# A change to a kernel

A Trainium2 kernel in Tile for eight cores. Each change is traced through the code before it is run; then its result is given, and at the end why.

## The inputs

From the reference program:

~~~python
kernel_name = 'mk_cond_seq_d2_seqx_r4_c5be8f'
~~~

The reference program's inputs, by name, type and shape, before any split over the cores:

~~~text
x: bfloat16 [64, 64, 256]
cond_256: bfloat16 [64, 64]
L0_cond_norm_w: bfloat16 [256, 64]
L0_cond_up_w: bfloat16 [2048, 256]
L0_cond_down_w: bfloat16 [256, 1024]
L1_cond_Wd: bfloat16 [128, 256]
L1_cond_bd: bfloat16 [128]
L1_cond_Wu: bfloat16 [256, 128]
L1_cond_bu: bfloat16 [256]
L1_cond_Wdd: bfloat16 [32768, 64]
L1_cond_bdd: bfloat16 [32768]
L1_cond_Wdu: bfloat16 [32768, 64]
L1_cond_bdu: bfloat16 [32768]
~~~

## The kernel

This version passes the check below.

~~~python
import concourse.bass as bass
import concourse.tile as tile
from concourse import mybir
from concourse.libnrt import PhysicalAddress, get_dma_mask_from_physical, logical_to_physical_core_id
from concourse.masks import make_identity
AF = mybir.ActivationFunctionType
ALU = mybir.AluOpType
AX = mybir.AxisListType
BF = mybir.dt.bfloat16
F16 = mybir.dt.float16
F32 = mybir.dt.float32
ALL = ("core_a", "core_b", "hbm")
GROUPS = [list(range(8))]
def input_shard_spec():
    return {
        "x": (ALL, None, None),
        "L0_cond_down_w": (None, ALL),
        "L1_cond_Wd": (ALL, None),
        "L1_cond_Wu": (ALL, None),
        "L1_cond_Wdd": (ALL, None),
        "L1_cond_bdd": (ALL,),
        "L1_cond_Wdu": (ALL, None),
        "L1_cond_bdu": (ALL,),
    }
def kernel(tc: tile.TileContext, ins: dict, outs: list) -> None:
    nc = tc.nc
    x = ins["x"]
    cond = ins["cond_256"]
    norm_w = ins["L0_cond_norm_w"]
    up_w = ins["L0_cond_up_w"]
    down_w = ins["L0_cond_down_w"]
    Wd, bd = ins["L1_cond_Wd"], ins["L1_cond_bd"]
    Wu, bu = ins["L1_cond_Wu"], ins["L1_cond_bu"]
    Wdd, bdd = ins["L1_cond_Wdd"], ins["L1_cond_bdd"]
    Wdu, bdu = ins["L1_cond_Wdu"], ins["L1_cond_bdu"]
    out = outs[0]
    E = mybir.EngineType
    with (
        tc.sbuf_pool(name="const", bufs=1) as cp,
        tc.sbuf_pool(name="work", bufs=2) as wp,
        tc.psum_pool(name="ps", bufs=2) as pp,
        tc.manual_schedule(engines={E.PE, E.Activation, E.DVE, E.Pool, E.SP}),
    ):
        asum = cp.tile([128, 1], F32, name="asum")
        asums = cp.tile([128, 8, 1], F32, name="asums")
        dnS = cp.tile([128, 256], BF, name="dnS")
        wdT = cp.tile([128, 8, 256], BF, name="wdT")
        gsrc = [cp.tile([128, 8, 256], BF, name=f"gsrc{w}") for w in range(2)]
        grecv = [cp.tile([128, 8, 256], BF, name=f"grecv{w}") for w in range(2)]
        fin = [cp.tile([128, 256], BF, name=f"fin{t}") for t in range(4)]
        every = [cp.tile([128, 8, 256], BF, name=f"every{t}") for t in range(4)]
        up_sb = [[cp.tile([128, 4, 256], BF, name=f"up_sb{hf}{g}") for g in range(2)] for hf in range(2)]
        upT = [[cp.tile([128, 2, 512], BF, name=f"upT{hf}{g}") for g in range(2)] for hf in range(2)]
        dn_sb = cp.tile([128, 2, 128], BF, name="dn_sb")
        cond2 = cp.tile([64, 2, 64], BF, name="cond2")
        wdd = cp.tile([128, 32, 64], BF, name="wdd")
        x_sb = cp.tile([128, 4, 256], BF, name="x_sb")
        nw = cp.tile([128, 2, 64], BF, name="nw")
        wdu = cp.tile([128, 32, 64], BF, name="wdu")
        wd_n = cp.tile([16, 256], BF, name="wd_n")
        bdd_n = cp.tile([16, 256], BF, name="bdd_n")
        wu_n = cp.tile([32, 128], BF, name="wu_n")
        bdu_n = cp.tile([32, 128], BF, name="bdu_n")
        bd_sb = cp.tile([128, 1], BF, name="bd_sb")
        bu_sb = cp.tile([128, 256], BF, name="bu_sb")
        idb = cp.tile([128, 128], BF, name="idb")
        idf = cp.tile([128, 128], F32, name="idf")
        idh = cp.tile([128, 128], F16, name="idh")
        cTs = cp.tile([128, 64], BF, name="cTs")
        cTu = cp.tile([128, 64], BF, name="cTu")
        ones = cp.tile([128, 128], F32, name="ones")
        mhalf = cp.tile([128, 4], F32, name="mhalf")
        warm = cp.tile([128, 8], F32, name="warm")
        wz = cp.tile([128, 512], BF, name="wz")
        nc.vector.memset(warm[:], 0.0)
        nc.vector.memset(wz[:], 0.0)
        nc.vector.memset(ones[:], 1.0)
        def up_load(hf, g):
            r0 = (1024 if g == 0 else 0) + hf * 512
            nc.sync.dma_start(out=up_sb[hf][g][:], in_=up_w[r0:r0 + 512, :].rearrange("(j p) d -> p j d", p=128))
        up_load(0, 0)
        nc.scalar.dma_start(out=cond2[:], in_=cond[:, :].rearrange("b (o h) -> b o h", o=1).broadcast_to([64, 2, 64]))
        nc.sync.dma_start(out=x_sb[:], in_=x[:, :, :].rearrange("b s d -> (b s) d").rearrange("(t p) d -> p t d", p=128))
        nc.scalar.dma_start(out=nw[:], in_=norm_w[:, :].rearrange("(t p) h -> p t h", p=128))
        nc.scalar.activation(out=warm[:], in_=warm[:], func=AF.Gelu)
        up_load(0, 1)
        nc.sync.dma_start(out=dn_sb[:], in_=down_w[:, :].rearrange("(t p) f -> p t f", p=128))
        up_load(1, 0)
        up_load(1, 1)
        pid = nc.vector.partition_id()
        wps = pp.tile([128, 512], F32, name="wps", tag="gp")
        for i in range(5):
            nc.tensor.matmul(wps[:], lhsT=wz[:, 0:128], rhs=wz[:], start=True, stop=True)
        with tc.collective(
            replica_groups=GROUPS, sems=8,
            shared_outs=[asums[:], wdT[:], grecv[0][:], grecv[1][:]] + [e[:] for e in every],
        ) as cc:
            def gather(i, dst, src):
                cc.remote_dma_broadcast_einops(dst[:], src[:], remote_sem=cc.sems[i], repeat="R p f -> S p R f")
                cc.wait_inc(cc.sems[i], 16, acquire=[dst[:]])
            make_identity(nc, idb[:])
            nc.gpsimd.dma_start(out=bdd_n[:], in_=bdd[:].rearrange("(n d) -> n d", d=256))
            nc.gpsimd.dma_start(out=wd_n[:], in_=Wd[:, :])
            nc.gpsimd.dma_start(out=bdu_n[:], in_=bdu[:].rearrange("(d n) -> d n", n=128))
            nc.gpsimd.dma_start(out=wu_n[:], in_=Wu[:, :])
            nc.gpsimd.dma_start(out=bd_sb[:], in_=bd[:].rearrange("(p o) -> p o", o=1))
            nc.gpsimd.dma_start(out=bu_sb[:], in_=bu[:].rearrange("(o d) -> o d", o=1).broadcast_to([128, 256]))
            nc.gpsimd.memset(mhalf[:], -0.5)
            nc.vector.tensor_copy(out=idh[:], in_=idb[:])
            nc.vector.tensor_copy(out=idf[:], in_=idb[:])
            ups = {}
            def up_t(hf, g):
                ups[hf, g] = tp = pp.tile([128, 2, 4, 128], BF, name="tpu", tag="tr")
                for k in range(2):
                    for j in range(4):
                        nc.tensor.transpose(tp[:, k, j, :], up_sb[hf][g][:, j, k * 128:(k + 1) * 128], idb[:])
            def up_c(hf, g, copy):
                copy(out=upT[hf][g][:], in_=ups[hf, g][:].rearrange("p k j f -> p k (j f)"))
            hT = cp.tile([128, 2, 512], BF, name="hT")
            sc = cp.tile([128, 2, 8], F32, name="sc")
            xps = {}
            def x_t(tt):
                xps[tt] = xp = pp.tile([128, 2, 4, 64], BF, name="xp", tag="vp")
                for dt in range(2):
                    for u in range(2):
                        nc.tensor.transpose(xp[:, dt, 2 * u:2 * u + 2, :].rearrange("p b s -> p (b s)"), x_sb[:, tt * 2 + u, dt * 128:(dt + 1) * 128], idb[:])
            def x_c(tt):
                for dt in range(2):
                    nc.vector.tensor_tensor(
                        out=hT[:, dt, tt * 256:(tt + 1) * 256].rearrange("p (b s) -> p b s", b=4),
                        in0=xps[tt][:, dt, :, :],
                        in1=sc[:, dt, tt * 4:(tt + 1) * 4].rearrange("p (b o) -> p b o", o=1).broadcast_to([128, 4, 64]),
                        op=ALU.mult)
            wT = [cp.tile([128, 2048], BF, name=f"wT{w}") for w in range(2)]
            bases = [cp.tile([128, 32], F32, name=f"base{w}") for w in range(2)]
            base_n = cp.tile([16, 256], F32, name="base_n")
            base_un = cp.tile([32, 128], F32, name="base_un")
            bps, gts, mps, mts = {}, {}, {}, {}
            def base_pool(w):
                dst, bias, wgt = ((base_n, bdd_n, wd_n), (base_un, bdu_n, wu_n))[w]
                nc.gpsimd.tensor_scalar(out=dst[:], in0=bias[:], scalar1=0.1, scalar2=0.0, op0=ALU.mult, op1=ALU.add)
                nc.gpsimd.tensor_tensor(out=dst[:], in0=dst[:], in1=wgt[:], op=ALU.add)
            def base_t(w):
                if w == 0:
                    base_nv = base_n[:].rearrange("n (p t) -> n t p", t=2)
                    bps[0] = pp.tile([128, 2, 16], F32, name="bpd", tag="mm")
                    for t in range(2):
                        nc.tensor.transpose(bps[0][:, t, :], base_nv[:, t, :], idf[:16, :16])
                else:
                    bps[1] = pp.tile([128, 32], F32, name="bpu", tag="mm")
                    nc.tensor.transpose(bps[1][:], base_un[:], idf[:32, :32])
            def base_c(w):
                if w == 0:
                    nc.vector.tensor_copy(out=bases[0][:].rearrange("p (n t) -> p n t", t=2), in_=bps[0][:].rearrange("p t n -> p n t"))
                else:
                    nc.vector.tensor_copy(out=bases[1][:], in_=bps[1][:])
            def gen_t(w, g):
                src = wdd if w == 0 else wdu
                gts[w, g] = tp = pp.tile([128, 8, 128], BF, name="tp", tag="tr")
                for i in range(8):
                    e = g * 8 + i
                    nc.tensor.transpose(tp[:, i, :], src[:, 2 * e:2 * e + 2, :].rearrange("p s h -> p (s h)"), idb[:])
            def gen_tc(w, g, copy):
                tp = gts[w, g]
                if w == 0:
                    copy(out=wT[0][:].rearrange("q (p j) -> q j p", j=16)[:, g * 8:(g + 1) * 8, :], in_=tp[:])
                else:
                    copy(out=wT[1][:, g * 1024:(g + 1) * 1024], in_=tp[:].rearrange("q i p -> q (i p)"))
            def gen_m(w, m):
                mps[w, m] = mp = [pp.tile([128, 8, 64], F32, name="mp", tag="mm") for s in range(2)]
                for i in range(8):
                    e = m * 8 + i
                    for s in range(2):
                        nc.tensor.matmul(mp[s][:, i, :], lhsT=wT[w][s * 64:(s + 1) * 64, e * 128:(e + 1) * 128], rhs=cTs[s * 64:(s + 1) * 64, :], start=True, stop=True)
            def gen_o(w, m, s):
                ks = slice(m * 16 + s, (m + 1) * 16, 2)
                if w == 0:
                    o4 = gsrc[0][:].rearrange("p s (k b) -> p k s b", b=8)[:, ks]
                else:
                    o4 = gsrc[1][:].rearrange("p s (b k) -> p k s b", k=32)[:, ks]
                return o4, bases[w][:, ks].rearrange("p (k s b) -> p k s b", s=1, b=1).broadcast_to([128, 8, 8, 8])
            def gen_a(w, m, s):
                mts[w, m, s] = gt = wp.tile([128, 512], BF, name="gt", tag="gt", bufs=4)
                nc.scalar.copy(out=gt[:], in_=mps[w, m][s][:].rearrange("p k c -> p (k c)"))
            def gen_p(w, m, s):
                o4, bs = gen_o(w, m, s)
                nc.gpsimd.tensor_tensor(out=o4, in0=mts[w, m, s][:].rearrange("p (k s b) -> p k s b", s=8, b=8), in1=bs, op=ALU.add)
            def gen_v(w, m, s):
                o4, bs = gen_o(w, m, s)
                nc.vector.tensor_tensor(out=o4, in0=mps[w, m][s][:].rearrange("p k (s b) -> p k s b", b=8), in1=bs, op=ALU.add)
            def gen_x(w):
                cc.remote_dma_broadcast_einops(grecv[w][:], gsrc[w][:], remote_sem=cc.sems[2 + w], rearrange="R p S f -> S p R f")
                cc.wait_inc(cc.sems[2 + w], 16, acquire=[grecv[w][:]])
            hs, qqs, dqs, x1s, x1bs, qTs, x1Ts, gps, vps, gls, m_, s_, tps, dps, xtps, nps, dTs, upps = ({} for _ in range(18))
            e0 = cp.tile([128, 4], F32, name="e0")
            rm = cp.tile([128, 4], F32, name="rm")
            mw = cp.tile([128, 1], F32, name="mw")
            ss = cp.tile([128, 4], F32, name="ss")
            ms = cp.tile([128, 4], F32, name="ms")
            r = cp.tile([128, 4], F32, name="r")
            def UG(t, hf):
                gps[t, hf] = gp = pp.tile([128, 512], F32, name="gp", tag="gp")
                for k in range(2):
                    nc.tensor.matmul(gp[:], lhsT=hT[:, k, t * 128:(t + 1) * 128], rhs=upT[hf][0][:, k, :], start=(k == 0), stop=(k == 1))
            def UV(t, hf):
                vps[t, hf] = vp = pp.tile([128, 512], F32, name="vp", tag="vp")
                for k in range(2):
                    nc.tensor.matmul(vp[:], lhsT=hT[:, k, t * 128:(t + 1) * 128], rhs=upT[hf][1][:, k, :], start=(k == 0), stop=(k == 1))
            def G(t, hf):
                gls[t, hf] = gl = wp.tile([128, 512], BF, name="gl", tag="gl", bufs=3)
                nc.scalar.activation(out=gl[:], in_=gps[t, hf][:], func=AF.Gelu, scale=r[:, t:t + 1])
            def H(t, hf):
                if hf == 0:
                    hs[t] = wp.tile([128, 1026], BF, name="h", tag="h", bufs=4)
                nc.vector.tensor_tensor(out=hs[t][:, hf * 512:(hf + 1) * 512], in0=vps[t, hf][:], in1=gls[t, hf][:], op=ALU.mult)
            def R(t, hf):
                if hf == 0:
                    nc.vector.tensor_reduce(out=hs[t][:, 1024:1025], in_=hs[t][:, 0:512], axis=AX.X, op=ALU.max, apply_absolute_value=True)
                    return
                am = wp.tile([128, 1], F32, name="am", tag="am")
                nc.vector.tensor_reduce(out=am[:], in_=hs[t][:, 512:1025], axis=AX.X, op=ALU.max, apply_absolute_value=True)
                m_[t] = wp.tile([128, 1], F32, name="m", tag="m", bufs=4)
                nc.vector.tensor_scalar(out=m_[t][:], in0=am[:], scalar1=e0[:, t:t + 1], scalar2=1.0 / 127.0, op0=ALU.max, op1=ALU.mult)
                s_[t] = wp.tile([128, 1], F32, name="s_", tag="s_", bufs=4)
                nc.vector.reciprocal(out=s_[t][:], in_=m_[t][:])
            def QQ(t, eng, u0=0, u1=2):
                if u0 == 0:
                    qqs[t] = wp.tile([128, 1024], F16, name="qq", tag="qq", bufs=3)
                sl = slice(u0 * 512, u1 * 512)
                eng.tensor_scalar(out=qqs[t][:, sl], in0=hs[t][:, sl], scalar1=s_[t][:], scalar2=1536.0, op0=ALU.mult, op1=ALU.add)
            def DQ(t):
                dqs[t] = wp.tile([128, 1], F32, name="dq", tag="dq", bufs=4)
                nc.gpsimd.tensor_tensor(out=dqs[t][:], in0=m_[t][:], in1=rm[:, t:t + 1], op=ALU.mult)
            def Q(t, j0=0, j1=8):
                tps[t, j0] = tp = pp.tile([128, j1 - j0, 128], F16, name="tpq", tag="tr")
                for j in range(j0, j1):
                    nc.tensor.transpose(tp[:, j - j0, :], qqs[t][:, j * 128:(j + 1) * 128], idh[:])
            def QC(t, eng, j0=0, j1=8):
                if j0 == 0:
                    qTs[t] = wp.tile([128, 8, 128], BF, name="qT", tag="qT")
                if eng == "a":
                    nc.scalar.activation(out=qTs[t][:, j0:j1, :], in_=tps[t, j0][:], func=AF.Copy, bias=-1536.0)
                else:
                    nc.vector.tensor_scalar(out=qTs[t][:, j0:j1, :], in0=tps[t, j0][:], scalar1=-1536.0, scalar2=None, op0=ALU.add)
            def D(t, j0=0, j1=8):
                if j0 == 0:
                    dps[t] = pp.tile([128, 256], F32, name="dp", tag="mm")
                for j in range(j0, j1):
                    nc.tensor.matmul(dps[t][:], lhsT=qTs[t][:, j, :], rhs=wdT[:, j, :], start=(j == 0), stop=(j == 7))
            def DX(t):
                x1s[t] = wp.tile([128, 256], BF, name="x1", tag="x1", bufs=4)
                nc.vector.scalar_tensor_tensor(out=x1s[t][:], in0=dps[t][:], scalar=dqs[t][:], in1=x_sb[:, t, :], op0=ALU.mult, op1=ALU.add)
            def XB(t):
                x1bs[t] = wp.tile([128, 256], F32, name="x1b", tag="x1b", bufs=4)
                nc.gpsimd.tensor_tensor(out=x1bs[t][:], in0=x1s[t][:], in1=bu_sb[:], op=ALU.add)
            def X(t):
                xtps[t] = xtp = pp.tile([128, 2, 128], BF, name="xtp", tag="tr")
                x1v = x1s[t][:].rearrange("q (p t) -> q t p", t=2)
                for dt in range(2):
                    nc.tensor.transpose(xtp[:, dt, :], x1v[:, dt, :], idb[:])
            def XC(t, copy):
                x1Ts[t] = wp.tile([128, 2, 128], BF, name="x1T", tag="x1T")
                copy(out=x1Ts[t][:], in_=xtps[t][:])
            def N(t):
                nps[t] = np_ = pp.tile([128, 128], F32, name="np_", tag="mm")
                for b in range(2):
                    bb = t * 2 + b
                    for dt in range(2):
                        nc.tensor.matmul(
                            np_[:, b * 64:(b + 1) * 64],
                            lhsT=grecv[0][:].rearrange("p r (n t b) -> p (r n) t b", b=8, t=2)[:, :, dt, bb],
                            rhs=x1Ts[t][:, dt, b * 64:(b + 1) * 64], start=(dt == 0), stop=(dt == 1))
            def NC(t):
                dTs[t] = wp.tile([128, 128], BF, name="dT", tag="dT", bufs=4)
                nc.scalar.activation(out=dTs[t][:], in_=nps[t][:], func=AF.Relu, bias=bd_sb[:])
            def P(t):
                upps[t] = upp = pp.tile([128, 256], F32, name="upp", tag="mm")
                for b in range(2):
                    bb = t * 2 + b
                    nc.tensor.matmul(upp[b * 64:(b + 1) * 64, :].rearrange("p (r k) -> p r k", r=8), lhsT=dTs[t][:, b * 64:(b + 1) * 64], rhs=grecv[1][:].rearrange("p r (b k) -> p r b k", b=8)[:, :, bb, :], start=True, stop=True)
            def F(t):
                nc.vector.tensor_tensor(out=fin[t][:], in0=upps[t][:], in1=x1bs[t][:], op=ALU.add)
            def S(t):
                ofl = out[:, :, :].rearrange("b s d -> (b s) d").rearrange("(r t p) d -> t p r d", r=8, t=4)
                for arm in tc.SwitchCoreId([E.Pool, E.SP], n=128):
                    rank = arm.logical % 8
                    root = arm.logical - rank
                    phys = [logical_to_physical_core_id(root + q, arm.node_id_4) for q in range(8)]
                    to = PhysicalAddress.from_phys(phys[0], node_id=arm.node_id_4)
                    masks = [get_dma_mask_from_physical(p, phys[0]) for p in phys]
                    cc.remote_dma(every[t][:, rank, :], fin[t][:], remote_sem=cc.sems[4 + t], pid=to.pnc, routing_id=to.rid, dma_engine_mask=masks[rank])
                    if rank == 0:
                        cc.wait_inc(cc.sems[4 + t], sum(m.bit_count() for m in masks), acquire=[every[t][:]])
                        nc.sync.dma_start(out=ofl[t], in_=every[t][:])
            acopy, vcopy = nc.scalar.copy, nc.vector.tensor_copy
            def square(t, eng):
                junk = wp.tile([128, 256], BF, name="junk", tag="junk", bufs=4)
                if eng == "a":
                    nc.scalar.activation(out=junk[:], in_=x_sb[:, t, :], func=AF.Square, accum_out=ss[:, t:t + 1])
                else:
                    nc.vector.tensor_tensor_reduce(out=junk[:], in0=x_sb[:, t, :], in1=x_sb[:, t, :], scale=1.0, scalar=0.0, op0=ALU.mult, op1=ALU.add, accum_out=ss[:, t:t + 1])
            up_t(0, 0)
            up_c(0, 0, vcopy)
            square(0, "a")
            square(1, "a")
            square(3, "a")
            ctp = pp.tile([128, 64], BF, name="ctp", tag="mm")
            nc.tensor.transpose(ctp[:], cond2[:].rearrange("b j h -> b (j h)"), idb[:64, :64])
            nwp = pp.tile([128, 128], BF, name="nwp", tag="mm")
            nc.tensor.transpose(nwp[:], nw[:].rearrange("p t h -> p (t h)"), idb[:])
            nc.vector.tensor_copy(out=cTu[:], in_=ctp[:])
            nwT = cp.tile([128, 128], BF, name="nwT")
            nc.vector.tensor_copy(out=nwT[:], in_=nwp[:])
            square(2, "v")
            x_t(0)
            scps = [pp.tile([128, 64], F32, name="scp", tag="mm") for dt in range(2)]
            for dt in range(2):
                nc.tensor.matmul(scps[dt][:], lhsT=nwT[dt * 64:(dt + 1) * 64, :], rhs=cTu[dt * 64:(dt + 1) * 64, :], start=True, stop=True)
            for dt in range(2):
                nc.vector.tensor_scalar(out=sc[:, dt, :], in0=scps[dt][:, bass.ds(pid * 8, 8)], scalar1=1.0, scalar2=None, op0=ALU.add)
            nc.vector.tensor_scalar(out=ms[:], in0=ss[:], scalar1=1.0 / 256, scalar2=1e-6, op0=ALU.mult, op1=ALU.add)
            x_c(0)
            junk2 = cp.tile([128, 256], BF, name="junk2")
            nc.scalar.activation(out=junk2[:], in_=dn_sb[:].rearrange("p t f -> p (t f)"), func=AF.Abs, accum_out=asum[:])
            gather(0, asums, asum)
            nc.gpsimd.tensor_tensor(out=r[:], in0=ms[:], in1=mhalf[:], op=ALU.pow)
            nc.scalar.dma_start(out=wdd[:], in_=Wdd[:, :].rearrange("(p j) h -> p j h", j=32))
            nc.scalar.dma_start(out=wdu[:, 0:16, :], in_=Wdu[0:2048, :].rearrange("(d p) h -> p d h", p=128))
            up_t(0, 1)
            up_c(0, 1, vcopy)
            x_t(1)
            tpd = pp.tile([128, 256], BF, name="tpd", tag="mm")
            for dt in range(2):
                nc.tensor.transpose(tpd[:, dt * 128:(dt + 1) * 128], dn_sb[:, dt, :], idb[:])
            dnT = cp.tile([128, 256], BF, name="dnT")
            nc.vector.tensor_copy(out=dnT[:], in_=tpd[:])
            nc.vector.tensor_scalar(out=cTs[:], in0=cTu[:], scalar1=0.1, scalar2=None, op0=ALU.mult)
            UG(0, 0)
            G(0, 0)
            smp = pp.tile([128, 8], F32, name="smp", tag="mm")
            nc.tensor.matmul(smp[:], lhsT=ones[:], rhs=asums[:].rearrange("p r o -> p (r o)"), start=True, stop=True)
            sms = cp.tile([128, 1], F32, name="sms")
            nc.vector.tensor_reduce(out=sms[:], in_=smp[:], axis=AX.X, op=ALU.add)
            ir = cp.tile([128, 4], F32, name="ir")
            nc.vector.reciprocal(out=ir[:], in_=r[:])
            nc.vector.tensor_scalar(out=mw[:], in0=sms[:], scalar1=1.0 / (256 * 1024), scalar2=1e-5, op0=ALU.mult, op1=ALU.max)
            nc.vector.tensor_scalar(out=e0[:], in0=ir[:], scalar1=1e-5, scalar2=None, op0=ALU.mult)
            sw = cp.tile([128, 1], F32, name="sw")
            nc.vector.reciprocal(out=sw[:], in_=mw[:])
            nc.vector.tensor_scalar(out=rm[:], in0=r[:], scalar1=mw[:], scalar2=None, op0=ALU.mult)
            tq = cp.tile([128, 256], BF, name="tq")
            nc.vector.tensor_scalar(out=tq[:], in0=dnT[:], scalar1=sw[:], scalar2=192.0, op0=ALU.mult, op1=ALU.add)
            tq2 = cp.tile([128, 256], BF, name="tq2")
            nc.vector.tensor_scalar(out=tq2[:], in0=tq[:], scalar1=193.0, scalar2=191.0, op0=ALU.min, op1=ALU.max)
            nc.vector.tensor_scalar(out=dnS[:], in0=tq2[:], scalar1=-192.0, scalar2=None, op0=ALU.add)
            nc.vector.memset(wdu[:, 16, 0:2], 0.0)
            base_pool(0)
            gather(1, wdT, dnS)
            nc.sync.dma_start(out=wdu[:, 16:32, :], in_=Wdu[2048:4096, :].rearrange("(d p) h -> p d h", p=128))
            base_pool(1)
            up_t(1, 0)
            up_c(1, 0, acopy)
            UV(0, 0)
            H(0, 0)
            up_t(1, 1)
            up_c(1, 1, vcopy)
            x_c(1)
            UG(0, 1)
            G(0, 1)
            UV(0, 1)
            H(0, 1)
            base_t(0)
            base_c(0)
            gen_t(0, 0)
            gen_tc(0, 0, acopy)
            R(0, 0)
            gen_t(0, 1)
            gen_tc(0, 1, acopy)
            R(0, 1)
            QQ(0, nc.gpsimd)
            DQ(0)
            UG(1, 0)
            UV(1, 0)
            G(1, 0)
            H(1, 0)
            R(1, 0)
            gen_m(0, 0)
            gen_a(0, 0, 0)
            gen_a(0, 0, 1)
            gen_p(0, 0, 0)
            gen_p(0, 0, 1)
            UG(1, 1)
            UV(1, 1)
            G(1, 1)
            H(1, 1)
            gen_m(0, 1)
            gen_a(0, 1, 0)
            gen_a(0, 1, 1)
            gen_p(0, 1, 0)
            gen_p(0, 1, 1)
            gen_x(0)
            R(1, 1)
            Q(0)
            QC(0, "a")
            QQ(1, nc.gpsimd)
            DQ(1)
            UG(2, 0)
            UV(2, 0)
            G(2, 0)
            H(2, 0)
            R(2, 0)
            base_t(1)
            base_c(1)
            gen_t(1, 0)
            gen_tc(1, 0, acopy)
            UG(2, 1)
            UV(2, 1)
            G(2, 1)
            H(2, 1)
            gen_t(1, 1)
            gen_tc(1, 1, acopy)
            R(2, 1)
            D(0)
            DX(0)
            XB(0)
            UG(3, 0)
            UV(3, 0)
            G(3, 0)
            H(3, 0)
            R(3, 0)
            gen_m(1, 0)
            gen_a(1, 0, 0)
            gen_a(1, 0, 1)
            gen_p(1, 0, 0)
            gen_p(1, 0, 1)
            Q(1)
            QC(1, "a")
            UG(3, 1)
            UV(3, 1)
            G(3, 1)
            gen_m(1, 1)
            gen_a(1, 1, 0)
            gen_a(1, 1, 1)
            gen_p(1, 1, 0)
            gen_p(1, 1, 1)
            gen_x(1)
            QQ(2, nc.gpsimd)
            DQ(2)
            H(3, 1)
            R(3, 1)
            QQ(3, nc.vector, 0, 1)
            QQ(3, nc.vector, 1, 2)
            DQ(3)
            X(0)
            XC(0, acopy)
            D(1)
            DX(1)
            XB(1)
            N(0)
            NC(0)
            Q(2)
            QC(2, "a")
            X(1)
            XC(1, acopy)
            P(0)
            F(0)
            S(0)
            Q(3, 0, 4)
            QC(3, "a", 0, 4)
            D(2)
            DX(2)
            XB(2)
            Q(3, 4, 8)
            QC(3, "v", 4, 8)
            N(1)
            NC(1)
            D(3, 0, 4)
            X(2)
            XC(2, acopy)
            D(3, 4, 8)
            DX(3)
            P(1)
            F(1)
            S(1)
            N(2)
            NC(2)
            XB(3)
            X(3)
            XC(3, vcopy)
            P(2)
            F(2)
            S(2)
            N(3)
            NC(3)
            P(3)
            F(3)
            S(3)
~~~

## The check

Each version is built for the chip and then run in the instruction-level simulator with its race detector on. The run must end, and the outputs must be finite and agree with the reference within bounds. A version can fail by a data race, a semaphore race, a deadlock, NaN or inf, wrong values, a read of memory that it has not written, or a refusal by the build. The simulator fills memory that was never written with NaN and refuses most reads of bytes that still belong to an earlier tile. Tile gives a tile its slot at its first write; tiles of one tag take their slots in the order in which the code first writes them, while other ready work may be reordered; a deadlock over slots is found when the kernel is built. The race detector takes semaphore waits and drains, with what follows from them, as order. Queue order serves between TensorE's matmuls and transposes, except in the row-tile case below; on another engine it does not order a compute instruction's write after an earlier compute instruction's read, whatever the distance. It also counts as data races, when nothing orders them, two engines on one PSUM bank and 32-partition quadrant, reads included; two matmuls from different row tiles of one tiling mode into one bank and quadrant; and two Pool instructions in which different Q7 cores both read or both write the same 16 partitions, the cores being counted from each operand's start partition. A wait on an engine's compute instruction covers its earlier compute instructions. Most reads of SBUF or PSUM bytes last written under another tensor's name are refused, padding included.

## Change 1, to the kernel above

~~~diff
--- before.py
+++ after.py
@@ -174,10 +174,7 @@
                         nc.tensor.matmul(mp[s][:, i, :], lhsT=wT[w][s * 64:(s + 1) * 64, e * 128:(e + 1) * 128], rhs=cTs[s * 64:(s + 1) * 64, :], start=True, stop=True)
             def gen_o(w, m, s):
                 ks = slice(m * 16 + s, (m + 1) * 16, 2)
-                if w == 0:
-                    o4 = gsrc[0][:].rearrange("p s (k b) -> p k s b", b=8)[:, ks]
-                else:
-                    o4 = gsrc[1][:].rearrange("p s (b k) -> p k s b", k=32)[:, ks]
+                o4 = gsrc[w][:].rearrange("p s (k b) -> p k s b", b=8)[:, ks]
                 return o4, bases[w][:, ks].rearrange("p (k s b) -> p k s b", s=1, b=1).broadcast_to([128, 8, 8, 8])
             def gen_a(w, m, s):
                 mts[w, m, s] = gt = wp.tile([128, 512], BF, name="gt", tag="gt", bufs=4)
@@ -277,7 +274,7 @@
                 upps[t] = upp = pp.tile([128, 256], F32, name="upp", tag="mm")
                 for b in range(2):
                     bb = t * 2 + b
-                    nc.tensor.matmul(upp[b * 64:(b + 1) * 64, :].rearrange("p (r k) -> p r k", r=8), lhsT=dTs[t][:, b * 64:(b + 1) * 64], rhs=grecv[1][:].rearrange("p r (b k) -> p r b k", b=8)[:, :, bb, :], start=True, stop=True)
+                    nc.tensor.matmul(upp[b * 64:(b + 1) * 64, :].rearrange("p (r k) -> p r k", r=8), lhsT=dTs[t][:, b * 64:(b + 1) * 64], rhs=grecv[1][:].rearrange("p r (k b) -> p r k b", b=8)[:, :, :, bb], start=True, stop=True)
             def F(t):
                 nc.vector.tensor_tensor(out=fin[t][:], in0=upps[t][:], in1=x1bs[t][:], op=ALU.add)
             def S(t):
@@ -328,7 +325,6 @@
             nc.scalar.dma_start(out=wdu[:, 0:16, :], in_=Wdu[0:2048, :].rearrange("(d p) h -> p d h", p=128))
             up_t(0, 1)
             up_c(0, 1, vcopy)
-            x_t(1)
             tpd = pp.tile([128, 256], BF, name="tpd", tag="mm")
             for dt in range(2):
                 nc.tensor.transpose(tpd[:, dt * 128:(dt + 1) * 128], dn_sb[:, dt, :], idb[:])
@@ -361,44 +357,47 @@
             up_t(1, 0)
             up_c(1, 0, acopy)
             UV(0, 0)
-            H(0, 0)
             up_t(1, 1)
             up_c(1, 1, vcopy)
-            x_c(1)
+            H(0, 0)
             UG(0, 1)
             G(0, 1)
             UV(0, 1)
             H(0, 1)
+            x_t(1)
             base_t(0)
             base_c(0)
             gen_t(0, 0)
             gen_tc(0, 0, acopy)
+            x_c(1)
             R(0, 0)
             gen_t(0, 1)
-            gen_tc(0, 1, acopy)
             R(0, 1)
             QQ(0, nc.gpsimd)
             DQ(0)
             UG(1, 0)
             UV(1, 0)
             G(1, 0)
+            gen_tc(0, 1, acopy)
             H(1, 0)
-            R(1, 0)
             gen_m(0, 0)
-            gen_a(0, 0, 0)
+            gen_v(0, 0, 0)
             gen_a(0, 0, 1)
-            gen_p(0, 0, 0)
             gen_p(0, 0, 1)
             UG(1, 1)
             UV(1, 1)
             G(1, 1)
-            H(1, 1)
             gen_m(0, 1)
-            gen_a(0, 1, 0)
+            gen_v(0, 1, 0)
             gen_a(0, 1, 1)
-            gen_p(0, 1, 0)
             gen_p(0, 1, 1)
             gen_x(0)
+            H(1, 1)
+            R(1, 0)
+            base_t(1)
+            base_c(1)
+            gen_t(1, 0)
+            gen_tc(1, 0, acopy)
             R(1, 1)
             Q(0)
             QC(0, "a")
@@ -408,70 +407,64 @@
             UV(2, 0)
             G(2, 0)
             H(2, 0)
-            R(2, 0)
-            base_t(1)
-            base_c(1)
-            gen_t(1, 0)
-            gen_tc(1, 0, acopy)
+            gen_t(1, 1)
+            gen_tc(1, 1, acopy)
+            D(0)
+            DX(0)
+            gen_m(1, 0)
+            gen_v(1, 0, 0)
+            gen_a(1, 0, 1)
+            gen_p(1, 0, 1)
             UG(2, 1)
             UV(2, 1)
             G(2, 1)
+            gen_m(1, 1)
+            gen_v(1, 1, 0)
+            gen_a(1, 1, 1)
+            gen_p(1, 1, 1)
+            gen_x(1)
             H(2, 1)
-            gen_t(1, 1)
-            gen_tc(1, 1, acopy)
-            R(2, 1)
-            D(0)
-            DX(0)
             XB(0)
+            R(2, 0)
             UG(3, 0)
             UV(3, 0)
             G(3, 0)
-            H(3, 0)
-            R(3, 0)
-            gen_m(1, 0)
-            gen_a(1, 0, 0)
-            gen_a(1, 0, 1)
-            gen_p(1, 0, 0)
-            gen_p(1, 0, 1)
+            R(2, 1)
+            QQ(2, nc.gpsimd)
+            DQ(2)
             Q(1)
             QC(1, "a")
+            H(3, 0)
             UG(3, 1)
             UV(3, 1)
             G(3, 1)
-            gen_m(1, 1)
-            gen_a(1, 1, 0)
-            gen_a(1, 1, 1)
-            gen_p(1, 1, 0)
-            gen_p(1, 1, 1)
-            gen_x(1)
-            QQ(2, nc.gpsimd)
-            DQ(2)
+            X(0)
+            XC(0, acopy)
             H(3, 1)
+            R(3, 0)
+            N(0)
+            NC(0)
             R(3, 1)
+            D(1)
             QQ(3, nc.vector, 0, 1)
             QQ(3, nc.vector, 1, 2)
             DQ(3)
-            X(0)
-            XC(0, acopy)
-            D(1)
             DX(1)
             XB(1)
-            N(0)
-            NC(0)
             Q(2)
             QC(2, "a")
+            Q(3, 0, 4)
             X(1)
-            XC(1, acopy)
             P(0)
             F(0)
             S(0)
-            Q(3, 0, 4)
             QC(3, "a", 0, 4)
+            XC(1, acopy)
+            Q(3, 4, 8)
+            QC(3, "v", 4, 8)
             D(2)
             DX(2)
             XB(2)
-            Q(3, 4, 8)
-            QC(3, "v", 4, 8)
             N(1)
             NC(1)
             D(3, 0, 4)
@@ -482,9 +475,9 @@
             P(1)
             F(1)
             S(1)
+            XB(3)
             N(2)
             NC(2)
-            XB(3)
             X(3)
             XC(3, vcopy)
             P(2)
~~~

### Trace

1. Hunks in order.
 - `gen_o`: both `w` now view `gsrc[w]` as `p s (k b)`.
 - `P`: the `rhs` view of `grecv[1]` becomes `(k b)`, indexed `[:, :, :, bb]`.
 - `x_t(1)` moves from before `tpd` to after `H(0, 1)` (tag vp); `x_c(1)` moves after `gen_tc(0, 0)`.
 - `H(0, 0)` moves after `up_c(1, 1)`; `gen_tc(0, 1)` moves after `G(1, 0)`.
 - `gen_a` plus `gen_p` for s=0 becomes `gen_v` on VectorE in all four (w, m) places (tags mm, gt; buffer `gsrc`).
 - `H(1, 1)`, `R(1, 0)`, `base_t(1)`, `base_c(1)`, both `gen_t(1, ·)`, `D(0)`, `gen_m(1, ·)` and `gen_x(1)` are moved (tags tr, mm, semaphore 3).
 - The tail reorders `R`, `QQ(2)`, `H(3, 0)`, `X(0)`, `N(0)`, `D(1)`, `Q(3, ·)`, `XC(1)` and `XB(3)`.

2. Layout of w=1. Does the consumer still find the right element? The writer puts item (k, s, b) at `gsrc[1][p, s, k*8+b]`. The exchange `R p S f -> S p R f` leaves f untouched, so receiver S gets `grecv[1][p, R, k*8+b]`. `P` reads, at `bb`, offset R*256 + k*8 + bb, for 8×32 = 256 columns, into `upp` viewed `(r k)` with k=32. For bb=3, R=1, k=31 the offset is 256+248+3=507, inside 2048. The old pair used b*32+k on both sides; both sides changed together. The moving operand has a fixed 16-byte step within one partition, with partitions from dim 0. Values agree.

3. New VectorE operands in `gen_v`. `mps[w, m][0]` is fp32 `[128, 8, 64]`, viewed `[128, 8, 8, 8]`. `in1` is `bases[w][:, ks]`, 8 columns broadcast to `[128, 8, 8, 8]`; `o4` has the same shape. For m=1, s=0, ks is 16,18,…,30: 8 items. There are three free dims each, one PSUM tensor input, one SBUF input and a bf16 SBUF output. The Trainium skill's PSUM page allows VectorE one tensor input from PSUM, and every operand starts at partition 0. The instruction is legal.

4. Do VectorE (s=0) and Pool (s=1) clash on `gsrc`? The even and odd k occupy separate 8-element runs, k*8…k*8+7, so their bytes are disjoint. All 32 k are covered: 0,2,…,14; 1,3,…,15; then 16 to 31. `gen_x(w)` reads all of `gsrc[w]` after both kinds of writer in code order, so Tile makes it wait on VectorE and Pool. Both layouts are fully written. The sum now takes fp32 PSUM instead of a bf16 copy, which rounds less.

5. Inputs of the moved generator calls. `gen_m(0, 0)` reads `wT[0]` columns 0–1023; the strided `gen_tc(0, g)` writes make that need both g. `gen_tc(0, 1)` now follows `G(1, 0)` but still precedes `gen_m(0, 0)`. `base_c(0)` precedes `gen_v(0, 0, 0)`. For w=1, `gen_tc(1, 0)` and `gen_tc(1, 1)` both precede `gen_m(1, 0)`, and `base_c(1)` precedes `gen_v(1, 0, 0)`. Closed.

6. Tag vp, two slots, first-write order: x_t(0), UV00, UV01, x_t(1), UV10, UV11, UV20, UV21, UV30, UV31. UV01 needs `x_c(0)`; x_t(1) needs `H(0, 0)`; UV10 needs `H(0, 1)`; UV11 needs `x_c(1)`; UV20 needs `H(1, 0)`; UV21 needs `H(1, 1)`, which sits before `R(1, 0)`; UV30 needs `H(2, 0)`; UV31 needs `H(2, 1)`. Each reader stands earlier in the code. `hT` columns 256–511 come from `x_c(1)` and are first read by `UG(2, 0)`, later; `UG(1, ·)` uses columns 128–255 from `x_c(0)`.

7. Tag gp: wps, UG00, UG01, UG10 and so on; from UG10 on each needs the `G` two places back, all earlier. Tag gl, three slots: G11 needs `H(0, 0)`, G20 `H(0, 1)`, G21 `H(1, 0)`, G30 `H(1, 1)`, G31 `H(2, 0)`; all earlier.

8. Tag tr, two slots, from the generator on: gen_t00, gen_t01, gen_t10, Q0, gen_t11, Q1, X0, Q2, Q3a, X1, Q3b, X2, X3.
 - gen_t10 needs `gen_tc(0, 0)`; Q0 needs the delayed `gen_tc(0, 1)`, already past; gen_t11 needs `gen_tc(1, 0)`; Q1 needs `QC(0)`; X0 needs `gen_tc(1, 1)`.
 - Q2 needs `QC(1)`; Q3a needs `XC(0)`; X1 needs `QC(2)`; Q3b needs `QC(3, "a", 0, 4)`, which stands between `S(0)` and `XC(1)`; X2 needs `XC(1)`; X3 needs `QC(3, "v", 4, 8)`.
 - The tightest is Q3b, and its release does not depend on Q3b. No cycle.

9. Tag mm, two slots, from smp: smp, bpd, mp00 pair, mp01 pair, bpu, dp0, mp10 pair, mp11 pair, N0, D1, P0, D2, N1, D3, P1, N2, P2, N3, P3.
 - The mp00 pair needs the `sms` reduce and `base_c(0)`. The mp01 pair needs `gen_v(0, 0, 0)` and `gen_a(0, 0, 1)`. bpu needs `gen_v(0, 1, 0)`; dp0 needs `gen_a(0, 1, 1)`.
 - The mp10 pair needs `base_c(1)` and `DX(0)`, both before `gen_m(1, 0)`. The mp11 pair needs `gen_v(1, 0, 0)` and `gen_a(1, 0, 1)`. N0 needs `gen_v(1, 1, 0)`; D1 needs `gen_a(1, 1, 1)`.
 - P0 needs `NC(0)`, D2 `DX(1)`, N1 `F(0)`, D3 `DX(2)`, P1 `NC(1)`, N2 `DX(3)`, P2 `F(1)`, N3 `NC(2)`, P3 `F(2)`. Every one is earlier.
 - PSUM stays at four tags of two banks, eight in all.

10. Bank conflicts. `gen_m` sends s=0 (rows 0–63) and s=1 (rows 64–127) to two separate live tiles, so different row tiles never share a bank there. A reused bank is written only after its reader, which itself waited for the earlier matmuls. VectorE reads `mp[0]` and ScalarE reads `mp[1]`: two banks. No collision.

11. Work tags. gt receives four tiles in four slots instead of eight. qq, three slots: QQ3 needs `Q(0)`, long past. qT, two slots: QC2 needs `D(0)`; `QC(3, "a", 0, 4)` needs `D(1)`, which now precedes `QQ(3)`. x1T: XC2 needs `N(0)`, XC3 needs `N(1)`. h has four tiles in four slots.

12. Reductions and tail. `R(t, 0)` writes column 1024, and `R(t, 1)` reads 512–1024. `R(1, 0)` then `R(1, 1)`, `R(2, 0)` then `R(2, 1)`, and `R(3, 0)` then `R(3, 1)` keep that order, each after both `H`. `QQ(2)` follows `R(2, 1)`. `DX(1)` follows `D(1)` and `DQ(1)`. `XB(0)` precedes `F(0)`; `XB(3)` follows `DX(3)` and precedes `F(3)`. Each removed call has exactly one replacement, except the four s=0 pairs turned into `gen_v`.

13. Semaphores. `gen_x(0)`, `gen_x(1)`, then `S(0)` to `S(3)` stay in this order, using 2, 3, 4 to 7, once each. `XB(3)` follows `S(1)` on Pool; in `S` only rank 0 waits, for sends that need nothing from rank 0's later work. No circular wait arises between cores.

14. Weighing: no fault has been found. The riskiest new access is the split write of `gsrc` by VectorE and Pool with the new `(k b)` layout; it closes on `ks = slice(m * 16 + s, (m + 1) * 16, 2)` and on the matching `b=8)[:, :, :, bb]` in `P`. Next is the slot order of tag mm around `D(0)`, closed by `DX(0)` before `gen_m(1, 0)`. The forecast is that the version passes.

Verdict before the run: it passes the check (chance of passing: 90 in 100).

### Result

The version passed the check.

## Why change 1 passed

A near version deadlocked:

~~~text
concourse.bass_interp.DeadlockException: Deadlock detected!
Tile mp_497 (needed by I-499, InstMatmult from kernel.py::174) is waiting for a slot of tag 'mm' of pool 'ps' (bufs=2); all of that tag's slots are held by dp_487, mp_496.
If the tiles on a line above must be live at the same time, raise bufs= for their tag or give some of them another tag.
Core 0, ins I-500, InstMatmult from kernel.py::174 deadlocked waiting for instruction I-499, InstMatmult from kernel.py::174 to start in instruction I-500
Core 0, ins I-501, InstMatmult from kernel.py::174 deadlocked waiting for instruction I-500, InstMatmult from kernel.py::174 to start in instruction I-501
[cut]
~~~

From that version to this one:

~~~diff
--- before.py
+++ after.py
@@ -326,5 +326,4 @@
             up_t(0, 1)
             up_c(0, 1, vcopy)
-            x_t(1)
             tpd = pp.tile([128, 256], BF, name="tpd", tag="mm")
             for dt in range(2):
@@ -366,8 +365,10 @@
             UV(0, 1)
             H(0, 1)
+            x_t(1)
             base_t(0)
             base_c(0)
             gen_t(0, 0)
             gen_tc(0, 0, acopy)
+            x_c(1)
             R(0, 0)
             gen_t(0, 1)
@@ -380,5 +381,4 @@
             gen_tc(0, 1, acopy)
             H(1, 0)
-            x_c(1)
             gen_m(0, 0)
             gen_v(0, 0, 0)
@@ -411,9 +411,9 @@
             gen_tc(1, 1, acopy)
             D(0)
+            DX(0)
             gen_m(1, 0)
             gen_v(1, 0, 0)
             gen_a(1, 0, 1)
             gen_p(1, 0, 1)
-            DX(0)
             UG(2, 1)
             UV(2, 1)
~~~

The easiest place to break was tag `mm`, with two slots, around `D(0)`. `gen_m(1, 0)` takes two `mp` tiles and alternates `s` in its matmuls, so it needs both slots. At that point `D(0)` holds one with `dp` until `DX(0)` reads `dps[0]`.

Here `DX(0)` comes directly after `D(0)` and before `gen_m(1, 0)`. VectorE frees the slot first, because `DX(0)` depends only on `D(0)` and earlier work. `base_c(1)` has released the other slot.

In the near version `DX(0)` stood after `gen_v(1, 0, 0)` on VectorE. The message says `mp_497`, needed by I-499, waits while `dp_487` and `mp_496` hold both slots. Read against the code, `mp_496` is the `s=0` tile and `mp_497` the `s=1` tile. `gen_v(1, 0, 0)` reads the first tile, whose later matmuls queue behind I-499 on TensorE. `DX(0)` queues behind that `gen_v`, so `dp_487` is never released.

The rule comes from the code and the message: `bufs=2`, and under `tc.manual_schedule` each engine keeps code order.

The new `gsrc` layout holds because writer and reader both use `k*8 + b`.

The trace in hindsight. The forecast was right. Step 9 decided it: "The mp10 pair needs `base_c(1)` and `DX(0)`, both before `gen_m(1, 0)`", which is exactly the order the near version lacked; step 14 names it again as a risk. The recounts agree: offset 507 in step 2, four `gt` tiles in step 11, and the slot orders of `tr` and `mm` in steps 8 and 9. The result settles the `(k b)` values and the split writes to `gsrc` by VectorE and Pool for this simulator; a chip run was not run.

To carry over. When a consumer on an in-order engine is moved or added, check that a tile holding one of two slots is released before code that needs both slots, and that its releasing instruction is not queued behind a reader of those new tiles.
